# A change to a kernel

A Trainium2 kernel in raw Bass. Each change is traced through the code before it is run; then its result is given, and at the end why.

## The inputs

The reference program's inputs, by name, type and shape:

~~~text
x: float32 [8, 256, 128]
ctx_1024: float32 [8, 256, 128]
mask_BxSxS2_bf1: bool [8, 256, 256]
L0_attn_mem: float32 [64, 128]
L0_attn_wq: float32 [128, 128]
L0_attn_wk: float32 [128, 128]
L0_attn_wv: float32 [128, 128]
L0_attn_wo: float32 [128, 128]
L0_attn_w1: float32 [512, 128]
L0_attn_b1: float32 [512]
L0_attn_w2: float32 [128, 512]
L0_attn_b2: float32 [128]
L0_attn_lin1: float32 [128, 128]
L0_attn_lin2: float32 [128, 128]
L0_attn_alpha: float32 []
L0_attn_theta: float32 []
L0_xattn_wq: float32 [128, 128]
L0_xattn_bq: float32 [128]
L0_xattn_wk: float32 [128, 128]
L0_xattn_bk: float32 [128]
L0_xattn_wv: float32 [128, 128]
L0_xattn_bv: float32 [128]
L0_xattn_wo: float32 [128, 128]
L0_xattn_bo: float32 [128]
L0_ffn_router_w: float32 [8, 128]
L0_ffn_w1: float32 [8, 128, 512]
L0_ffn_w2: float32 [8, 512, 128]
L1_attn_W_Q: float32 [128, 128]
L1_attn_W_K: float32 [128, 128]
L1_attn_W_V: float32 [128, 128]
L1_xattn_igate_w: float32 [8, 384]
L1_xattn_igate_b: float32 [8]
L1_xattn_fgate_w: float32 [8, 384]
L1_xattn_fgate_b: float32 [8]
L1_xattn_out_w: float32 [128]
L1_ffn_gate_w: float32 [8, 128]
L1_ffn_gate_b: float32 [8]
L1_ffn_expert_w: float32 [8, 128, 128]
L1_ffn_expert_b: float32 [8, 128]
~~~

## The kernel

This version passes the check below. Parts that the changes do not touch are left out, as marked.

~~~python
from contextlib import ExitStack
import concourse.bass as bass
from concourse import mybir
F32 = mybir.dt.float32
BF16 = mybir.dt.bfloat16
U8 = mybir.dt.uint8
U32 = mybir.dt.uint32
ALU = mybir.AluOpType
ACT = mybir.ActivationFunctionType
AX = mybir.AxisListType
P = 128
B, S, D = 8, 256, 128
NB = 2
STEPS = B // NB
T = NB * S
NC = T // P
QC = S // P
M = 64
KW = M + S
HID = 512
FC = HID // P
H0, DH0 = 4, 32
WIN = 64
KB = P + WIN
H1, DH1 = 16, 8
E = 8
CAP = int(1.25 * B * S * 2 / E) + 1
H2, DH2 = 8, 16
EPS = 1e-5
NEG = -float(2 ** 100)
TERMS = [(0, 0), (0, 1), (0, 2), (1, 0), (1, 1), (2, 0)]
class Signal:
    def __init__(self, sem, per=1, primed=0):
        self.sem, self.per, self.primed = sem, per, primed
    def at(self, step, n=None):
        return self.sem, step * self.per + (self.per if n is None else n) + self.primed
    def before(self, step):
        return self.sem, step * self.per + self.primed
    def prime(self, eng):
        eng.sem_inc(self.sem, self.primed)
def wait_apart(eng, passed, sem, value):
    eng.wait_ge(sem, value)
    eng.sem_inc(passed.sem, 1)
class Chain:
    def __init__(self, eng, links, step):
        self.eng, self.links, self.step, self.n = eng, links, step, 0
    def link(self, ins, apart=None):
        self.n += 1
        ins.then_inc(self.links.sem, 1)
        if apart:
            wait_apart(self.eng, apart, *self.links.at(self.step, self.n))
        else:
            self.eng.wait_ge(*self.links.at(self.step, self.n))
    def close(self):
        assert self.n == self.links.per, (self.links.sem, self.n)
def decoder_kernel(nc, a, out, parts_dram):
    with ExitStack() as ctx:
        def sb(name, shape, dt=F32, scope=ctx):
            return scope.enter_context(nc.sbuf_tensor(name, shape, dt))
        def signal(name, per=1, primed=0):
            return Signal(ctx.enter_context(nc.semaphore(name)), per, primed)
        bank = [ctx.enter_context(nc.psum_tensor(f"bank{i}", [P, 512], F32)) for i in range(8)]
        square = ["L0_attn_wqT", "L0_attn_wkT", "L0_attn_wvT", "L0_attn_woT", "L0_attn_lin1T", "L0_attn_lin2T",
                  "L0_xattn_wqT", "L0_xattn_wkT", "L0_xattn_wvT", "L0_xattn_woT",
                  "L1_attn_W_Q", "L1_attn_W_K", "L1_attn_W_V"]
# ... lines 66 to 103 left out
        eps = sb("eps", [P, 1])
        vT_all = sb("vT_all", [P, STEPS * T])
        hT = sb("hT", [P, FC, T + M])
        load_w = signal("load_w", 16)
        passed = signal("passed")
        const_ready = signal("const_ready")
        zeros_made = signal("zeros_made", 6)
# ... lines 111 to 113 left out
        xin_loaded = signal("xin_loaded", 16)
        xtok_loaded = signal("xtok_loaded", 16)
        mem_qk = signal("mem_qk")
        mem_q_done = signal("mem_q_done")
# ... lines 118 to 124 left out
        NU = NB * QC + 1
# ... lines 126 to 142 left out
        zd_ready = signal("zd_ready", NC + 1, primed=1)
# ... lines 144 to 147 left out
        grads_ready = signal("grads_ready", NC + 1, primed=1)
        grads_added = signal("grads_added", 1, primed=1)
        dve_a = signal("dve_a", 2 * NU + 1 + 3 * (NC + 1))
        act_a = signal("act_a", NC + 1)
        upd_pe = signal("upd_pe")
        upd_dve = signal("upd_dve")
        updated = signal("updated")
        q_stack = sb("q_stack", [P, H1 // 2, T], BF16)
        k_stack = sb("k_stack", [P, H1 // 2, 2, T], BF16)
        v_aug = sb("v_aug", [P, NC, H1, 32])
        neg_max = sb("neg_max", [96, S], BF16)
        seen = sb("seen", [P, E])
# ... lines 160 to 166 left out
        x_in_used = signal("x_in_used", primed=1)
        ctx_used = signal("ctx_used", primed=1)
# ... lines 169 to 172 left out
        lin1 = signal("lin1")
        lin_ready = signal("lin_ready")
        g_ready = signal("g_ready", 2)
        merged = signal("merged")
        merged_tr = signal("merged_tr")
        LN = 6
        var_ready = signal("var_ready", LN)
        rstd_ready = signal("rstd_ready", LN)
        x_norm = signal("x_norm", LN * NC)
# ... lines 182 to 190 left out
        q_parts_ready = signal("q_parts_ready", 3)
        k_saved = signal("k_saved", 16)
        q_saved = [signal(f"q_saved{j}", 16) for j in range(3)]
        q_stacked = signal("q_stacked", 16 * 12)
        k_stacked = signal("k_stacked", 16 * 12)
        v_aug_ready = signal("v_aug_ready")
        XU = NB * H1
# ... lines 198 to 203 left out
        G = 4
# ... lines 205 to 241 left out
        MU = NB * H2
        DEEP = 3
# ... lines 244 to 252 left out
        fl_ready = signal("fl_ready")
        fmax_ready = signal("fmax_ready")
        fe_ready = signal("fe_ready")
        FU = NC * 2
        f_ready = signal("f_ready", FU)
        f_act = signal("f_act", FU, primed=1)
        f_added = signal("f_added", FU, primed=1)
        out_saved = signal("out_saved", 16, primed=16)
        fb_ready = signal("fb_ready")
        dve_b = signal("dve_b", 90)
        pool_b = signal("pool_b", 2)
        scope_a = ExitStack()
        xin = sb("xin", [P, NB, KW], scope=scope_a)
        xtok = sb("xtok", [P, NC + 1, P], scope=scope_a)
        qT_mem = sb("qT_mem", [P, M], scope=scope_a)
# ... lines 268 to 295 left out
        X = sb("X", [P, NC, P], scope=scope_b)
        XT = sb("XT", [P, T], scope=scope_b)
        Y = sb("Y", [P, NC, P], scope=scope_b)
        R = sb("R", [P, NC, P], scope=scope_b)
        bn = sb("bn", [P, NC, 6], scope=scope_b)
        mv = sb("mv", [P, NC, 2], scope=scope_b)
        deviation = sb("deviation", [P, NC], scope=scope_b)
        rstd = sb("rstd", [P, NC], scope=scope_b)
# ... lines 304 to 329 left out
        fgate = sb("fgate", [P, NB, E], scope=scope_b)
        stage = ExitStack()
        memT = sb("memT", [P, T], scope=stage)
        g1 = sb("g1", [P, T], scope=stage)
# ... lines 334 to 365 left out
        cT = sb("cT", [P, 2, 4, S + P], scope=stage)
        o5 = add_q[:].rearrange("p (b g) s -> p b g s", b=NB)
        den = sb("den", [P, NC, H2], scope=stage)
        hh = o_tok[:].rearrange("p c (h d) -> p c h d", d=DH2)
        hm = sb("hm", [P, 2, NC * H2], scope=stage)
        hrs = sb("hrs", [P, NC * H2], scope=stage)
        gl_act = cT[:].rearrange("p g j s -> p (g j s)")[:, 0:1024].rearrange("p (n f) -> p n f", n=2)
        stage.close()
        stage = ExitStack()
        fb_row = sb("fb_row", [1, 1, E * P], scope=stage)
# ... lines 376 to 380 left out
        def s_banks(u):
            return (bank[5], bank[6]) if u % 2 == 0 else (bank[0], bank[2])
        v_banks = (bank[4], bank[7])
        mlp_banks = (bank[5], bank[6], bank[3], bank[4])
        def zd_banks(c):
            return ((bank[5], bank[6]), (bank[4], bank[2]), (bank[7], bank[1]))[c % 3]
        def q_bank(b, h):
            return bank[4 + h % 4] if b == 0 else bank[4 + h % 2]
        def m_banks(n):
            return ((bank[4], bank[6]), (bank[5], bank[7]), (bank[0], bank[1]))[n % DEEP]
        def k_bank(b, h):
            return bank[6 + h % 2] if b == 0 else bank[4 + h % 4]
        loads_w = [(w[n][:], a[n]) for n in square] + [
            (w1T[:], a["L0_attn_w1T"]), (w2[:], a["L0_attn_w2"]),
            (w2T[:], a["L0_attn_w2T"].rearrange("(k p) d -> p k d", p=P)),
            (b1[:], a["L0_attn_b1_cols"]),
            (b2[:], a["L0_attn_b2"].unsqueeze(1)),
            (b1_rows[:], a["L0_attn_b1"].partition_broadcast(P)),
            (rate[:, 0:1], a["L0_attn_alpha"].partition_broadcast(P)),
            (rate[:, 1:2], a["L0_attn_theta"].partition_broadcast(P)),
            (xtok[0:M, NC, :], a["L0_attn_mem"]),
            (xin[:, 0, 0:M], a["L0_attn_memT"]),
            (xin[:, 1, 0:M], a["L0_attn_memT"]),
        ]
        late_w = [
            (router[:], a["L0_ffn_router_wT"]),
# ... lines 407 to 420 left out
                late_w.append((gates_b[r, :], a[f"L1_xattn_{gate_name}_b"].unsqueeze(1)))
                late_w.append((gates_w[:, b, :, r], a[f"L1_xattn_{gate_name}_wT"].rearrange("(j p) e -> p j e", p=P)))
        late_loaded = signal("late_loaded")
        def of_heads(n, part, s):
            return parts_dram[n, part].rearrange("(p s d) t -> s d p t", s=2, d=DH1)[s]
        @block.sync
        def _(sp):
            out_saved.prime(sp)
            for dst, src in loads_w:
                sp.dma_start(dst, src).then_inc(load_w.sem, 16)
            with sp.Fori(0, STEPS) as i:
                sp.wait_ge(*zd_ready.before(i))
                sp.dma_start(xin[:, :, M:KW], a["xT"][:, bass.ds(i * T, T)].rearrange("d (b t) -> d b t", b=NB)).then_inc(xin_loaded.sem, 16)
                sp.wait_ge(*grads_ready.before(i))
                sp.dma_start(xtok[:, 0:NC, :], a["x"].rearrange("b s d -> (b s) d")[bass.ds(i * T, T), :].rearrange("(c p) d -> p c d", p=P)).then_inc(xtok_loaded.sem, 16)
            sp.wait_ge(*updated.at(0))
            def load(i):
                rows = bass.ds(i * T, T)
                sp.wait_ge(*x_in_used.before(i))
                sp.dma_start(xT_in[:], a["xT"][:, rows]).then_inc(b_x_loaded.sem, 16)
                sp.dma_start(x_in[:], a["x"].rearrange("b s d -> (b s) d")[rows, :].rearrange("(c p) d -> p c d", p=P)).then_inc(b_x_loaded.sem, 16)
                sp.wait_ge(*ctx_used.before(i))
                sp.dma_start(ctxT[:], a["ctxT"][:, rows]).then_inc(b_ctx_loaded.sem, 16)
                sp.dma_start(ctx_tok[:], a["ctx_1024"].rearrange("b s d -> (b s) d")[rows, :].rearrange("(c p) d -> p c d", p=P)).then_inc(b_ctx_loaded.sem, 16)
                sp.dma_start(mask_q[:], a["mask_BxSxS2_bf1"].rearrange("b q k -> (b q) k")[rows, :].rearrange("(c p) k -> p c k", p=P)).then_inc(b_ctx_loaded.sem, 16)
                sp.dma_start(mask_k[:], a["maskT"].rearrange("b k q -> (b k) q")[rows, :].rearrange("(c p) q -> p c q", p=P)).then_inc(b_ctx_loaded.sem, 16)
                for h in range(H2):
                    r = slice(DH2 * h, DH2 * h + DH2)
                    sp.dma_start(kpad2[r, h, :], a["ctxT"][r, rows]).then_inc(b_ctx_loaded.sem, 16)
            def stack(i):
                sp.wait_ge(*k_parts_ready.at(i))
                sp.dma_start(parts_dram[0].rearrange("j d t -> d j t"), k_parts[:]).then_inc(k_saved.sem, 16)
                sp.wait_ge(*k_saved.at(i))
                for s in range(2):
                    for r, (_, part) in enumerate(TERMS):
                        sp.dma_start(k_stack[64 * s + DH1 * r:64 * s + DH1 * (r + 1), :, s, :], of_heads(0, part, s)).then_inc(k_stacked.sem, 16)
                for j in range(3):
                    sp.wait_ge(*q_parts_ready.at(i, j + 1))
                    sp.dma_start(parts_dram[1, j], q_parts[:, j, :]).then_inc(q_saved[j].sem, 16)
                for j in range(3):
                    sp.wait_ge(*q_saved[j].at(i))
                    for r in [r for r, term in enumerate(TERMS) if term[0] == j]:
                        for s in range(2):
                            sp.dma_start(q_stack[64 * s + DH1 * r:64 * s + DH1 * (r + 1)], of_heads(1, j, s)).then_inc(q_stacked.sem, 16)
            def save(i):
                sp.wait_ge(*x_norm.at(i))
                sp.dma_start(out.rearrange("b s d -> (b s) d")[bass.ds(i * T, T), :].rearrange("(c p) d -> p c d", p=P), Y[:]).then_inc(out_saved.sem, 16)
            load(0)
            with sp.Fori(0, STEPS - 1) as i:
                stack(i)
                load(i + 1)
                save(i)
            stack(STEPS - 1)
            save(STEPS - 1)
            sp.wait_ge(*out_saved.before(STEPS))
        @block.gpsimd
        def _(pool):
            bias_summed.prime(pool)
            def select(made, tile, op, fill, base, pattern, channel):
                made.link(pool.affine_select(out=tile, in_=tile, compare_op=op, fill=fill, base=base,
                                             pattern=pattern, channel_multiplier=channel))
# ... lines 482 to 528 left out
            with pool.Fori(0, STEPS) as i:
# ... lines 530 to 532 left out
                pool_chain.link(pool.tensor_copy(k_parts[:, 1, :], kr))
                pool.tensor_tensor(k_parts[:, 2, :], kr, k_parts[:, 1, :], ALU.subtract).then_inc(k_parts_ready.sem, 1)
                wait_apart(pool, passed, *b_ctx_loaded.at(i))
                pool.tensor_scalar(add_q[:], mask_q[:], -1.0, -NEG, ALU.add, ALU.mult)
                pool.tensor_scalar(add_k[:], mask_k[:], -1.0, -NEG, ALU.add, ALU.mult).then_inc(masks_ready.sem, 1)
                pool.wait_ge(*x_norm.at(i, NC))
                pool.tensor_tensor(R[:], X[:], x_bo_rows[:].unsqueeze(1).to_broadcast([P, NC, P]), ALU.add).then_inc(x_plus.sem, 1)
                pool.wait_ge(*x_norm.at(i, 2 * NC))
                pool.tensor_tensor(R[:], X[:], X[:], ALU.add).then_inc(x_twice.sem, 1)
                pool.tensor_scalar(v2_aug[:, :, :, 0:DH2], ctx_tok[:].rearrange("p c (h d) -> p c h d", h=H2), float(DH2) ** -0.5, None, ALU.mult).then_inc(v2_ready.sem, 1)
                pool_chain.close()
        @block.tensor
        def _(pe):
            for primed in (grads_ready, zd_ready):
                primed.prime(pe)
            pe.wait_ge(load_w.sem, 16 * len(loads_w))
            pe.wait_ge(*const_ready.at(0))
            pe.matmul(bank[1][:, 0:M], w["L0_attn_wqT"][:], xin[:, 0, 0:M], start=True, stop=True)
            pe.matmul(bank[1][:, M:2 * M], w["L0_attn_wkT"][:], xin[:, 0, 0:M], start=True, stop=True).then_inc(mem_qk.sem, 1)
            pe.wait_ge(*mem_q_done.at(0))
            pe.wait_ge(*mem_k_done.at(0))
            with pe.Fori(0, STEPS) as i:
                pe.wait_ge(*xin_loaded.at(i))
                pe.matmul(bank[5][:], w["L0_attn_wqT"][:], xin[:, :, M:KW], start=True, stop=True)
                pe.matmul(bank[6][:], w["L0_attn_wkT"][:], xin[:, :, M:KW], start=True, stop=True).then_inc(qk_ready.sem, 1)
                for b in range(NB):
                    for j, (k0, n) in enumerate([(0, P), (P, P), (2 * P, M)]):
# ... lines 560 to 565 left out
                def scores(u):
                    b, c = units[u]
                    if u >= 2:
                        pe.wait_ge(*max_a.at(i, u - 1))
                    for h in range(H0):
                        dst = s_banks(u)[h // 2]
                        col = (h % 2) * KB
                        if c is None:
                            last = pe.matmul(dst[0:M, col:col + M], qT_mem[:], kpad[:, h, 0, 0:M], start=True, stop=True)
                        else:
                            last = pe.matmul(dst[:, col:col + KB], qT[:, b * S + c * P:b * S + (c + 1) * P],
                                             kpad[:, h, b, c * P:c * P + KB], start=True, stop=True)
                    last.then_inc(scores_a.sem, 1)
                def transposes(u):
                    b, c = units[u]
                    if u == 0:
                        pe.wait_ge(*v_copied.at(i))
                    else:
                        pe.wait_ge(*pTa_copied.at(i, u))
                        pe.wait_ge(*pTb_copied.at(i, u))
                    wait_apart(pe, passed, *norm_a.at(i, u + 1))
                    s = u % 2
                    for h in range(H0):
                        if c is None:
                            last = pe.transpose(bank[3][0:M, h * P:h * P + M], probs[0:M, s, h, 0:M], ident[0:M, 0:M])
                        else:
                            pe.transpose(bank[3][:, h * P:(h + 1) * P], probs[:, s, h, 0:P], ident[:])
                            last = pe.transpose(bank[4][0:WIN, h * P:(h + 1) * P], probs[:, s, h, P:KB], ident[:])
                    last.then_inc(pT_a.sem, 1)
                def outputs(u):
                    b, c = units[u]
                    s = u % 2
                    pe.wait_ge(*pTb_copied.at(i, u + 1))
                    wait_apart(pe, passed, *pTa_copied.at(i, u + 1))
                    for h in range(H0):
                        r = slice(DH0 * h, DH0 * h + DH0)
                        if c is None:
                            last = pe.matmul(bank[1][r, 0:M], vtok[0:M, 0, 0, r], probsT_a[0:M, s, h * P:h * P + M], start=True, stop=True)
                        else:
                            dst = bank[7][r, (b * QC + c) * P:(b * QC + c + 1) * P]
                            pe.matmul(dst, vtok[:, b, c, r], probsT_a[:, s, h * P:(h + 1) * P], start=True, stop=False)
                            last = pe.matmul(dst, vtok[0:WIN, b, c + 1, r], probsT_b[:, s, h * P:(h + 1) * P], start=False, stop=True)
                    last.then_inc(pv_a.sem, 1)
# ... lines 609 to 614 left out
                        scores(u + 2)
                    transposes(u)
                    outputs(u)
                pe.wait_ge(*max_a.at(i))
                for k in range(FC):
                    pe.matmul(mlp_banks[k][:], w1T[:, k * P:(k + 1) * P], xin[:, :, M:KW], start=True, stop=True).then_inc(zT_a.sem, 1)
                pe.wait_ge(*oT_copied.at(i))
                pe.matmul(bank[0][:], w["L0_attn_woT"][:], oT[:, 0:T], start=True, stop=True).then_inc(swa_ready.sem, 1)
# ... lines 623 to 638 left out
                def z_and_dh(c):
                    n = P if c < NC else M
                    zb, db = zd_banks(c)
                    if c >= 3:
                        pe.wait_ge(*dz_ready.at(i, c - 2))
                    x_c = xin[:, c // QC, M + (c % QC) * P:M + (c % QC + 1) * P] if c < NC else xin[:, 0, 0:M]
                    pe.matmul(zb[0:n], x_c, w1T[:], start=True, stop=True)
                    pe.matmul(db[0:n], eT[:, c * P:c * P + n], w2[:], start=True, stop=True).then_inc(zd_ready.sem, 1)
# ... lines 647 to 662 left out
                last = pe.transpose(bank[4][:, k * P:(k + 1) * P], grad2[:, k * P:(k + 1) * P], ident[:])
            last.then_inc(upd_pe.sem, 1)
            pe.wait_ge(*updated.at(0))
            pe.wait_ge(*fb_ready.at(0))
            pe.wait_ge(late_loaded.sem, 16 * len(late_w))
            with pe.Fori(0, STEPS) as i:
                def x_transpose(n):
                    for c in range(NC):
                        pe.wait_ge(*x_norm.at(i, (n - 1) * NC + c + 1))
                        last = pe.transpose(bank[7][:, c * P:(c + 1) * P], X[:, c, :], ident[:])
                    last.then_inc(x_tr.sem, 1)
                    pe.wait_ge(*xt_ready.at(i, n))
# ... lines 675 to 700 left out
                def scores_q(b, h):
                    n = b * H1 + h
                    if b == 0 and h >= 4:
                        pe.wait_ge(*s_read.at(i, n - 3))
                    if b > 0 and h >= 2:
                        pe.wait_ge(*s_read.at(i, n - 1))
                    for c in range(QC):
                        last = pe.matmul(q_bank(b, h)[:, c * S:(c + 1) * S],
                                         q_stack[:, h // 2, b * S + c * P:b * S + (c + 1) * P],
                                         k_stack[:, h // 2, h % 2, b * S:(b + 1) * S], start=True, stop=True)
                    last.then_inc(s_ready.sem, 1)
                def maxima_T(b):
                    pe.wait_ge(*s_read.at(i, (b + 1) * H1))
                    for c in range(QC):
                        last = pe.transpose(bank[3][0:H1, c * P:(c + 1) * P], mx[:, c, :], ident[:])
                    last.then_inc(mx_tr.sem, 1)
# ... lines 717 to 729 left out
                def values(b, g):
                    pe.wait_ge(*exp_ready.at(i, b * H1 + 4 * g + 4))
                    for c in range(QC):
                        for j in range(4):
                            last = pe.matmul(bank[g // 2][32 * j:32 * j + 32, (g % 2) * S:(g % 2 + 1) * S],
                                             v_aug[:, b * QC + c, 4 * g + j, :], pT[:, g % 2, j, c, :],
                                             start=(c == 0), stop=(c == QC - 1))
                    last.then_inc(pv_ready.sem, 1)
                def outputs_T(b):
                    pe.wait_ge(*o_copied.at(i, 2 * b + 2))
                    if b > 0:
                        pe.wait_ge(*o_tok_ready.at(i, b))
                    for g in range(G):
                        for c in range(QC):
                            last = pe.transpose(bank[2 + c][:, g * P:(g + 1) * P], o_heads[:, g, c * P:(c + 1) * P], ident[:])
                    last.then_inc(o_tr.sem, 1)
# ... lines 746 to 779 left out
                def up(n):
                    e, k = n // FC, n % FC
                    if n >= 4:
                        pe.wait_ge(*he_ready.at(i, n - 3))
                    pe.matmul(bank[4 + n % 4][:], moe_w1[:, e, k * P:(k + 1) * P], XT[:], start=True, stop=True).then_inc(up_ready.sem, 1)
                def down(e):
                    pe.wait_ge(*he_ready.at(i, (e + 1) * FC))
                    if e >= 2:
                        pe.wait_ge(*down_added.at(i, e - 1))
                    for c in range(NC):
                        for k in range(FC):
                            last = pe.matmul(bank[2 + e % 2][:, c * P:(c + 1) * P], he[:, e % 2, k, c * P:(c + 1) * P],
                                             moe_w2[:, e, k, :], start=(k == 0), stop=(k == FC - 1))
                    last.then_inc(down_ready.sem, 1)
# ... lines 794 to 836 left out
                def gate_products(j):
                    for b in range(NB):
                        last = pe.matmul(bank[0][0:32 + NB * H2, 0:S], gates_w[:, b, j, :], (XT if j == 0 else ctxT)[:, b * S:(b + 1) * S],
                                         start=(j == 1 and b == 0), stop=(j == 0 and b == NB - 1))
                    return last
# ... lines 842 to 847 left out
                GR = NB * H2
# ... lines 849 to 868 left out
                def mixed(n):
                    b, g = n // 2, n % 2
                    pe.wait_ge(*c_ready.at(i, 4 * n + 4))
                    for c, lo, q0, width in ((0, 0, 0, S), (1, S, P, P)):
                        for j in range(4):
                            last = pe.matmul(bank[2 + b][32 * j:32 * j + 32, g * S + q0:g * S + q0 + width],
                                             v2_aug[:, b * QC + c, 4 * g + j, :], cT[:, g, j, lo:lo + width],
                                             start=(c == 0), stop=(c == 1))
                    last.then_inc(pv2_ready.sem, 1)
# ... lines 878 to 888 left out
                            last = pe.transpose(bank[b][:, (c * 2 + g) * P:(c * 2 + g + 1) * P], o5[:, b, g, c * P:(c + 1) * P], ident[:])
                last.then_inc(o5_tr.sem, 1)
                x_transpose(5)
                pe.wait_ge(*rep_ready.at(i))
                for b in range(NB):
                    last = pe.matmul(bank[0][:, b * E:(b + 1) * E], pooled_rep[:, b, :], ffn_gw[:], start=True, stop=True)
                last.then_inc(fl_ready.sem, 1)
                for n in range(FU):
                    c, half = n // 2, n % 2
                    if n >= 4:
                        pe.wait_ge(*f_act.at(i, n - 3))
                    pe.matmul(bank[4 + n % 4][:], XT[:, c * P:(c + 1) * P], ffn_w[:, half * 512:(half + 1) * 512], start=True, stop=False)
                    pe.matmul(bank[4 + n % 4][:], row_sel[:], fb_parts[:, half * 512:(half + 1) * 512], start=False, stop=True).then_inc(f_ready.sem, 1)
        @block.scalar
        def _(act):
            f_act.prime(act)
            act.wait_ge(*sums_zero.at(0))
            for dst, src in late_w:
                act.dma_start(dst, src).then_inc(late_loaded.sem, 16)
            act.wait_ge(*mem_qk.at(0))
            act.copy(qT_mem[:], bank[1][:, 0:M]).then_inc(mem_q_done.sem, 1)
            with act.Fori(0, STEPS) as i:
                act.wait_ge(*qk_ready.at(i))
                act.copy(qT[:], bank[5][:]).then_inc(q_copied.sem, 1)
                for h in range(2, H0):
                    r = slice(DH0 * h, DH0 * h + DH0)
# ... lines 915 to 919 left out
                def exponentials(u):
                    n, keys, s = (M, M, u % 2) if units[u][1] is None else (P, KB, u % 2)
                    act.wait_ge(*max_a.at(i, u + 1))
                    for h in range(H0):
                        last = act.activation(probs[0:n, s, h, 0:keys], probs[0:n, s, h, 0:keys], ACT.Exp,
                                              bias=stats[0:n, s, 4 + h:5 + h], scale=float(DH0) ** -0.5,
                                              accum_out=stats[0:n, s, 8 + h:9 + h])
                    last.then_inc(exp_a.sem, 1)
# ... lines 928 to 954 left out
                for c in range(NC + 1):
# ... lines 956 to 959 left out
                    chain.link(act.activation(sg[0:n, s], zt[0:n, s], ACT.Tanh, scale=0.5))
                    act.activation(sg[0:n, s], sg[0:n, s], ACT.Copy, scale=0.5, bias=0.5).then_inc(sg_ready.sem, 1)
                chain.close()
            with act.Fori(0, STEPS) as i:
                def root(n):
                    act.wait_ge(*var_ready.at(i, n))
                    act.activation(deviation[:], mv[:, :, 1], ACT.Sqrt, bias=eps[:, 0:1]).then_inc(rstd_ready.sem, 1)
                def x_copy(n):
                    root(n)
                    act.wait_ge(*x_tr.at(i, n))
                    act.copy(XT[:], bank[7][:]).then_inc(xt_ready.sem, 1)
# ... lines 971 to 978 left out
                act.activation(g1[:], bank[3][:], ACT.Tanh, scale=0.5).then_inc(g_ready.sem, 1)
                act.wait_ge(*lin_ready.at(i))
                act.activation(g2[:], bank[4][:], ACT.Tanh, scale=0.5).then_inc(g_ready.sem, 1)
                act.wait_ge(*k_parts_ready.at(i))
                x_copy(1)
                for b in range(NB):
                    for h in range(H1):
# ... lines 986 to 1047 left out
                act.activation(fe[:], fl[:], ACT.Exp).then_inc(fe_ready.sem, 1)
                for n in range(FU):
                    act.wait_ge(*f_ready.at(i, n + 1))
                    if n >= 2:
                        act.wait_ge(*f_added.at(i, n - 1))
                    act.activation(gl_act[:, n % 2], bank[4 + n % 4][:], ACT.Gelu).then_inc(f_act.sem, 1)
                root(6)
        @block.vector
        def _(dve):
            for primed in (grads_added, f_added, x_in_used, ctx_used):
                primed.prime(dve)
            for t in (gates_w, dz_sum, e_sum, grad1, grad2):
                last = dve.memset(t[:], 0.0)
# ... lines 1061 to 1088 left out
                def normalise(u):
                    n, keys, s = (M, M, u % 2) if units[u][1] is None else (P, KB, u % 2)
                    dve.wait_ge(*exp_a.at(i, u + 1))
                    chain.link(dve.reciprocal(stats[0:n, s, 12:16], stats[0:n, s, 8:12]))
                    dve.tensor_tensor(probs[0:n, s, :, 0:keys], probs[0:n, s, :, 0:keys],
                                      stats[0:n, s, 12:16].unsqueeze(2).to_broadcast([n, H0, keys]), ALU.mult).then_inc(norm_a.sem, 1)
# ... lines 1095 to 1115 left out
                def biased(c):
                    n, s = (P if c < NC else M), c % 2
                    dve.wait_ge(*zd_ready.at(i, c + 1))
                    dve.tensor_tensor(zt[0:n, s], zd_banks(c)[0][0:n], b1_rows[0:n], ALU.add).then_inc(z_biased.sem, 1)
# ... lines 1120 to 1154 left out
            pro.link(dve.tensor_copy(fb_m[:], fb_row[:, 0]))
            dve.tensor_copy(fb_parts[32:33, :], fb_m[:])
            dve.tensor_tensor(fb_parts[64:65, :], fb_row[:, 0], fb_m[:], ALU.subtract).then_inc(fb_ready.sem, 1)
            with dve.Fori(0, STEPS) as i:
                chain = Chain(dve, dve_b, i)
                def layernorm(n, dst):
                    for c in range(NC):
                        last = dve.bn_stats(bn[:, c, :], R[:, c, :])
                    chain.link(last, passed)
                    for c in range(NC):
                        last = dve.bn_aggr(mv[:, c, :], bn[:, c, :])
                    last.then_inc(var_ready.sem, 1)
                    dve.wait_ge(*rstd_ready.at(i, n))
                    chain.link(dve.reciprocal(rstd[:], deviation[:]))
                    for c in range(NC):
                        dve.tensor_scalar(dst[:, c, :], R[:, c, :], mv[:, c, 0:1], rstd[:, c:c + 1], ALU.subtract, ALU.mult).then_inc(x_norm.sem, 1)
                dve.wait_ge(*v_b.at(i))
                dve.tensor_tensor(v_aug[:, :, :, 0:DH1], bank[0][:].rearrange("p (c h d) -> p c h d", c=NC, h=H1),
                                  x_bv_rows[:].rearrange("p (h d) -> p h d", h=H1).unsqueeze(1).to_broadcast([P, NC, H1, DH1]), ALU.add).then_inc(v_aug_ready.sem, 1)
                dve.wait_ge(*out_mem.at(i))
                dve.tensor_scalar(memT[:], bank[2][:], b2_new[:, 0:1], None, ALU.add).then_inc(memT_ready.sem, 1)
                dve.wait_ge(*g_ready.at(i, 1))
                dve.scalar_tensor_tensor(g1[:], g1[:], 1.0, vT_all[:, bass.ds(i * T, T)], ALU.add, ALU.mult)
                dve.wait_ge(*g_ready.at(i))
                chain.link(dve.scalar_tensor_tensor(g2[:], g2[:], 1.0, memT[:], ALU.add, ALU.mult))
                dve.tensor_tensor(g1[:], g1[:], g2[:], ALU.add).then_inc(merged.sem, 1)
                dve.wait_ge(*merged_tr.at(i))
                r_done = dve.scalar_tensor_tensor(R[:], bank[5][:].rearrange("p (c d) -> p c d", c=NC), 0.5, x_in[:], ALU.mult, ALU.add)
                r_done.then_inc(x_in_used.sem, 1)
                dve.wait_ge(*x_in_used.at(i))
                layernorm(1, X)
                dve.wait_ge(*q_b.at(i))
# ... lines 1187 to 1277 left out
                GR = NB * H2
# ... lines 1279 to 1345 left out
                chain.link(dve.tensor_reduce(fs[:, 0, :], fgate[:], AX.X, ALU.add))
                chain.link(dve.reciprocal(fs[:, 1, :], fs[:, 0, :]))
                chain.link(dve.tensor_tensor(fgate[:], fgate[:], fs[:, 1, :].unsqueeze(2).to_broadcast([P, NB, E]), ALU.mult))
                for n in range(FU):
                    c, half = n // 2, n % 2
                    b = c // QC
                    dve.wait_ge(*f_act.at(i, n + 1))
                    for j in range(4):
                        e = 4 * half + j
                        first = n % 2 == 0 and j == 0
                        ins = dve.scalar_tensor_tensor(R[:, c, :], gl_act[:, n % 2, j * P:(j + 1) * P], fgate[:, b, e:e + 1],
                                                       X[:, c, :] if first else R[:, c, :], ALU.mult, ALU.add)
                        if j < 3:
                            chain.link(ins)
                    ins.then_inc(f_added.sem, 1)
                    dve.wait_ge(*f_added.at(i, n + 1))
                dve.wait_ge(*out_saved.before(i))
                layernorm(6, Y)
                chain.close()
_TRANSPOSED = {"L0_attn_" + n + "T": "L0_attn_" + n for n in ("wq", "wk", "wv", "wo", "lin1", "lin2", "w1", "w2", "mem")}
_TRANSPOSED.update({"L0_xattn_" + n + "T": "L0_xattn_" + n for n in ("wq", "wk", "wv", "wo")})
_TRANSPOSED.update({"L0_ffn_router_wT": "L0_ffn_router_w", "L1_xattn_igate_wT": "L1_xattn_igate_w",
                    "L1_xattn_fgate_wT": "L1_xattn_fgate_w", "L1_ffn_gate_wT": "L1_ffn_gate_w"})
_PLAIN = ["x", "ctx_1024", "mask_BxSxS2_bf1", "L0_attn_mem", "L0_attn_w2", "L0_attn_b1", "L0_attn_b2",
# ... lines 1370 to 1372 left out
def kernel(**inputs):
# ... lines 1374 to 1389 left out
    for name, value in laid.items():
        value = _np.ascontiguousarray(value)
        arrays[f"in_{name}_dram"] = value
        args[name] = nc.dram_tensor(f"in_{name}_dram", value.shape, _mybir.dt.from_np(value.dtype), kind="ExternalInput").ap()
    out = nc.dram_tensor("out_0_dram", (B, S, D), _mybir.dt.float32, kind="ExternalOutput").ap()
    parts_dram = nc.dram_tensor("parts_dram", (2, 3, D, T), _mybir.dt.bfloat16, kind="Internal").ap()
# ... lines 1396 to 1399 left out
~~~

## The check

Each version is built for the chip and then run in the instruction-level simulator with its race detector on. The run must end, and the outputs must be finite and agree with the reference within bounds. A version can fail by a data race, a semaphore race, a deadlock, NaN or inf, wrong values, a read of memory that it has not written, or a refusal by the build. The simulator fills memory that was never written with NaN and refuses most reads of bytes that still belong to an earlier tile.

## Change 1, to the kernel above

~~~diff
--- before.py
+++ after.py
@@ -51,6 +51,12 @@
             wait_apart(self.eng, apart, *self.links.at(self.step, self.n))
         else:
             self.eng.wait_ge(*self.links.at(self.step, self.n))
+    def mark(self, ins):
+        self.n += 1
+        ins.then_inc(self.links.sem, 1)
+        return self.n
+    def wait(self, n):
+        self.eng.wait_ge(*self.links.at(self.step, n))
     def close(self):
         assert self.n == self.links.per, (self.links.sem, self.n)
 def decoder_kernel(nc, a, out, parts_dram):
@@ -104,7 +110,8 @@
         eps = sb("eps", [P, 1])
         vT_all = sb("vT_all", [P, STEPS * T])
         hT = sb("hT", [P, FC, T + M])
-        load_w = signal("load_w", 16)
+        first_loaded = signal("first_loaded")
+        load_w = signal("load_w")
         passed = signal("passed")
         const_ready = signal("const_ready")
         zeros_made = signal("zeros_made", 6)
@@ -152,8 +159,9 @@
         upd_pe = signal("upd_pe")
         upd_dve = signal("upd_dve")
         updated = signal("updated")
-        q_stack = sb("q_stack", [P, H1 // 2, T], BF16)
-        k_stack = sb("k_stack", [P, H1 // 2, 2, T], BF16)
+        SR = 2 * DH1 * len(TERMS)
+        q_stack = sb("q_stack", [SR, H1 // 2, T], BF16)
+        k_stack = sb("k_stack", [SR, H1 // 2, 2, T], BF16)
         v_aug = sb("v_aug", [P, NC, H1, 32])
         neg_max = sb("neg_max", [96, S], BF16)
         seen = sb("seen", [P, E])
@@ -191,7 +199,7 @@
         q_parts_ready = signal("q_parts_ready", 3)
         k_saved = signal("k_saved", 16)
         q_saved = [signal(f"q_saved{j}", 16) for j in range(3)]
-        q_stacked = signal("q_stacked", 16 * 12)
+        q_stacked = signal("q_stacked", 16 * len(TERMS))
         k_stacked = signal("k_stacked", 16 * 12)
         v_aug_ready = signal("v_aug_ready")
         XU = NB * H1
@@ -253,13 +261,16 @@
         fl_ready = signal("fl_ready")
         fmax_ready = signal("fmax_ready")
         fe_ready = signal("fe_ready")
-        FU = NC * 2
+        f_units = [(2 * cc + c, half) for cc in range(NC // 2) for half in range(2) for c in range(2)]
+        FU = len(f_units)
         f_ready = signal("f_ready", FU)
         f_act = signal("f_act", FU, primed=1)
-        f_added = signal("f_added", FU, primed=1)
-        out_saved = signal("out_saved", 16, primed=16)
+        f_added = signal("f_added", FU // 2)
+        out_saved = signal("out_saved", 16, primed=32)
         fb_ready = signal("fb_ready")
-        dve_b = signal("dve_b", 90)
+        r_zero = signal("r_zero")
+        dve_last = signal("dve_last", 2)
+        dve_b = signal("dve_b", 94)
         pool_b = signal("pool_b", 2)
         scope_a = ExitStack()
         xin = sb("xin", [P, NB, KW], scope=scope_a)
@@ -369,7 +380,7 @@
         hh = o_tok[:].rearrange("p c (h d) -> p c h d", d=DH2)
         hm = sb("hm", [P, 2, NC * H2], scope=stage)
         hrs = sb("hrs", [P, NC * H2], scope=stage)
-        gl_act = cT[:].rearrange("p g j s -> p (g j s)")[:, 0:1024].rearrange("p (n f) -> p n f", n=2)
+        gl_act = cT[:].rearrange("p g j s -> p (g j s)")[:, 0:2048].rearrange("p (n f) -> p n f", n=4)
         stage.close()
         stage = ExitStack()
         fb_row = sb("fb_row", [1, 1, E * P], scope=stage)
@@ -390,7 +401,11 @@
             return ((bank[4], bank[6]), (bank[5], bank[7]), (bank[0], bank[1]))[n % DEEP]
         def k_bank(b, h):
             return bank[6 + h % 2] if b == 0 else bank[4 + h % 4]
-        loads_w = [(w[n][:], a[n]) for n in square] + [
+        first_w = [(w[n][:], a[n]) for n in square[:3]] + [
+            (xin[:, 0, 0:M], a["L0_attn_memT"]),
+            (xin[:, 1, 0:M], a["L0_attn_memT"]),
+        ]
+        loads_w = [(w[n][:], a[n]) for n in square[3:]] + [
             (w1T[:], a["L0_attn_w1T"]), (w2[:], a["L0_attn_w2"]),
             (w2T[:], a["L0_attn_w2T"].rearrange("(k p) d -> p k d", p=P)),
             (b1[:], a["L0_attn_b1_cols"]),
@@ -399,8 +414,6 @@
             (rate[:, 0:1], a["L0_attn_alpha"].partition_broadcast(P)),
             (rate[:, 1:2], a["L0_attn_theta"].partition_broadcast(P)),
             (xtok[0:M, NC, :], a["L0_attn_mem"]),
-            (xin[:, 0, 0:M], a["L0_attn_memT"]),
-            (xin[:, 1, 0:M], a["L0_attn_memT"]),
         ]
         late_w = [
             (router[:], a["L0_ffn_router_wT"]),
@@ -421,18 +434,26 @@
                 late_w.append((gates_b[r, :], a[f"L1_xattn_{gate_name}_b"].unsqueeze(1)))
                 late_w.append((gates_w[:, b, :, r], a[f"L1_xattn_{gate_name}_wT"].rearrange("(j p) e -> p j e", p=P)))
         late_loaded = signal("late_loaded")
-        def of_heads(n, part, s):
-            return parts_dram[n, part].rearrange("(p s d) t -> s d p t", s=2, d=DH1)[s]
+        def of_heads(n, part):
+            return parts_dram[n, part].rearrange("(p f) t -> f p t", f=2 * DH1)
         @block.sync
         def _(sp):
             out_saved.prime(sp)
+            for dst, src in first_w:
+                sp.dma_start(dst, src).then_inc(first_loaded.sem, 16)
+            def load_xin(i):
+                sp.dma_start(xin[:, :, M:KW], a["xT"][:, bass.ds(i * T, T)].rearrange("d (b t) -> d b t", b=NB)).then_inc(xin_loaded.sem, 16)
+            def load_xtok(i):
+                sp.dma_start(xtok[:, 0:NC, :], a["x"].rearrange("b s d -> (b s) d")[bass.ds(i * T, T), :].rearrange("(c p) d -> p c d", p=P)).then_inc(xtok_loaded.sem, 16)
+            load_xin(0)
             for dst, src in loads_w:
                 sp.dma_start(dst, src).then_inc(load_w.sem, 16)
-            with sp.Fori(0, STEPS) as i:
-                sp.wait_ge(*zd_ready.before(i))
-                sp.dma_start(xin[:, :, M:KW], a["xT"][:, bass.ds(i * T, T)].rearrange("d (b t) -> d b t", b=NB)).then_inc(xin_loaded.sem, 16)
-                sp.wait_ge(*grads_ready.before(i))
-                sp.dma_start(xtok[:, 0:NC, :], a["x"].rearrange("b s d -> (b s) d")[bass.ds(i * T, T), :].rearrange("(c p) d -> p c d", p=P)).then_inc(xtok_loaded.sem, 16)
+            load_xtok(0)
+            with sp.Fori(0, STEPS - 1) as i:
+                sp.wait_ge(*zd_ready.at(i))
+                load_xin(i + 1)
+                sp.wait_ge(*grads_ready.at(i))
+                load_xtok(i + 1)
             sp.wait_ge(*updated.at(0))
             def load(i):
                 rows = bass.ds(i * T, T)
@@ -453,17 +474,17 @@
                 sp.wait_ge(*k_saved.at(i))
                 for s in range(2):
                     for r, (_, part) in enumerate(TERMS):
-                        sp.dma_start(k_stack[64 * s + DH1 * r:64 * s + DH1 * (r + 1), :, s, :], of_heads(0, part, s)).then_inc(k_stacked.sem, 16)
+                        lo = (2 * r + s) * DH1
+                        sp.dma_start(k_stack[lo:lo + DH1, :, s, :], of_heads(0, part)[DH1 * s:DH1 * (s + 1)]).then_inc(k_stacked.sem, 16)
                 for j in range(3):
                     sp.wait_ge(*q_parts_ready.at(i, j + 1))
                     sp.dma_start(parts_dram[1, j], q_parts[:, j, :]).then_inc(q_saved[j].sem, 16)
                 for j in range(3):
                     sp.wait_ge(*q_saved[j].at(i))
                     for r in [r for r, term in enumerate(TERMS) if term[0] == j]:
-                        for s in range(2):
-                            sp.dma_start(q_stack[64 * s + DH1 * r:64 * s + DH1 * (r + 1)], of_heads(1, j, s)).then_inc(q_stacked.sem, 16)
+                        sp.dma_start(q_stack[2 * DH1 * r:2 * DH1 * (r + 1)], of_heads(1, j)).then_inc(q_stacked.sem, 16)
             def save(i):
-                sp.wait_ge(*x_norm.at(i))
+                sp.wait_ge(*x_norm.at(i + 1, NC))
                 sp.dma_start(out.rearrange("b s d -> (b s) d")[bass.ds(i * T, T), :].rearrange("(c p) d -> p c d", p=P), Y[:]).then_inc(out_saved.sem, 16)
             load(0)
             with sp.Fori(0, STEPS - 1) as i:
@@ -535,9 +556,9 @@
                 wait_apart(pool, passed, *b_ctx_loaded.at(i))
                 pool.tensor_scalar(add_q[:], mask_q[:], -1.0, -NEG, ALU.add, ALU.mult)
                 pool.tensor_scalar(add_k[:], mask_k[:], -1.0, -NEG, ALU.add, ALU.mult).then_inc(masks_ready.sem, 1)
-                pool.wait_ge(*x_norm.at(i, NC))
+                pool.wait_ge(*x_norm.at(i, 2 * NC))
                 pool.tensor_tensor(R[:], X[:], x_bo_rows[:].unsqueeze(1).to_broadcast([P, NC, P]), ALU.add).then_inc(x_plus.sem, 1)
-                pool.wait_ge(*x_norm.at(i, 2 * NC))
+                pool.wait_ge(*x_norm.at(i, 3 * NC))
                 pool.tensor_tensor(R[:], X[:], X[:], ALU.add).then_inc(x_twice.sem, 1)
                 pool.tensor_scalar(v2_aug[:, :, :, 0:DH2], ctx_tok[:].rearrange("p c (h d) -> p c h d", h=H2), float(DH2) ** -0.5, None, ALU.mult).then_inc(v2_ready.sem, 1)
                 pool_chain.close()
@@ -545,12 +566,12 @@
         def _(pe):
             for primed in (grads_ready, zd_ready):
                 primed.prime(pe)
-            pe.wait_ge(load_w.sem, 16 * len(loads_w))
-            pe.wait_ge(*const_ready.at(0))
+            pe.wait_ge(first_loaded.sem, 16 * len(first_w))
             pe.matmul(bank[1][:, 0:M], w["L0_attn_wqT"][:], xin[:, 0, 0:M], start=True, stop=True)
             pe.matmul(bank[1][:, M:2 * M], w["L0_attn_wkT"][:], xin[:, 0, 0:M], start=True, stop=True).then_inc(mem_qk.sem, 1)
             pe.wait_ge(*mem_q_done.at(0))
             pe.wait_ge(*mem_k_done.at(0))
+            pe.wait_ge(*const_ready.at(0))
             with pe.Fori(0, STEPS) as i:
                 pe.wait_ge(*xin_loaded.at(i))
                 pe.matmul(bank[5][:], w["L0_attn_wqT"][:], xin[:, :, M:KW], start=True, stop=True)
@@ -615,6 +636,7 @@
                         scores(u + 2)
                     transposes(u)
                     outputs(u)
+                pe.wait_ge(load_w.sem, 16 * len(loads_w))
                 pe.wait_ge(*max_a.at(i))
                 for k in range(FC):
                     pe.matmul(mlp_banks[k][:], w1T[:, k * P:(k + 1) * P], xin[:, :, M:KW], start=True, stop=True).then_inc(zT_a.sem, 1)
@@ -663,12 +685,11 @@
                 last = pe.transpose(bank[4][:, k * P:(k + 1) * P], grad2[:, k * P:(k + 1) * P], ident[:])
             last.then_inc(upd_pe.sem, 1)
             pe.wait_ge(*updated.at(0))
-            pe.wait_ge(*fb_ready.at(0))
             pe.wait_ge(late_loaded.sem, 16 * len(late_w))
             with pe.Fori(0, STEPS) as i:
                 def x_transpose(n):
                     for c in range(NC):
-                        pe.wait_ge(*x_norm.at(i, (n - 1) * NC + c + 1))
+                        pe.wait_ge(*x_norm.at(i, n * NC + c + 1))
                         last = pe.transpose(bank[7][:, c * P:(c + 1) * P], X[:, c, :], ident[:])
                     last.then_inc(x_tr.sem, 1)
                     pe.wait_ge(*xt_ready.at(i, n))
@@ -889,12 +910,12 @@
                             last = pe.transpose(bank[b][:, (c * 2 + g) * P:(c * 2 + g + 1) * P], o5[:, b, g, c * P:(c + 1) * P], ident[:])
                 last.then_inc(o5_tr.sem, 1)
                 x_transpose(5)
+                pe.wait_ge(*fb_ready.at(0))
                 pe.wait_ge(*rep_ready.at(i))
                 for b in range(NB):
                     last = pe.matmul(bank[0][:, b * E:(b + 1) * E], pooled_rep[:, b, :], ffn_gw[:], start=True, stop=True)
                 last.then_inc(fl_ready.sem, 1)
-                for n in range(FU):
-                    c, half = n // 2, n % 2
+                for n, (c, half) in enumerate(f_units):
                     if n >= 4:
                         pe.wait_ge(*f_act.at(i, n - 3))
                     pe.matmul(bank[4 + n % 4][:], XT[:, c * P:(c + 1) * P], ffn_w[:, half * 512:(half + 1) * 512], start=True, stop=False)
@@ -902,11 +923,11 @@
         @block.scalar
         def _(act):
             f_act.prime(act)
+            act.wait_ge(*mem_qk.at(0))
+            act.copy(qT_mem[:], bank[1][:, 0:M]).then_inc(mem_q_done.sem, 1)
             act.wait_ge(*sums_zero.at(0))
             for dst, src in late_w:
                 act.dma_start(dst, src).then_inc(late_loaded.sem, 16)
-            act.wait_ge(*mem_qk.at(0))
-            act.copy(qT_mem[:], bank[1][:, 0:M]).then_inc(mem_q_done.sem, 1)
             with act.Fori(0, STEPS) as i:
                 act.wait_ge(*qk_ready.at(i))
                 act.copy(qT[:], bank[5][:]).then_inc(q_copied.sem, 1)
@@ -960,10 +981,12 @@
                     chain.link(act.activation(sg[0:n, s], zt[0:n, s], ACT.Tanh, scale=0.5))
                     act.activation(sg[0:n, s], sg[0:n, s], ACT.Copy, scale=0.5, bias=0.5).then_inc(sg_ready.sem, 1)
                 chain.close()
+            def roots(i, n):
+                act.wait_ge(*var_ready.at(i, n + 1))
+                act.activation(deviation[:], mv[:, :, 1], ACT.Sqrt, bias=eps[:, 0:1]).then_inc(rstd_ready.sem, 1)
             with act.Fori(0, STEPS) as i:
                 def root(n):
-                    act.wait_ge(*var_ready.at(i, n))
-                    act.activation(deviation[:], mv[:, :, 1], ACT.Sqrt, bias=eps[:, 0:1]).then_inc(rstd_ready.sem, 1)
+                    roots(i, n)
                 def x_copy(n):
                     root(n)
                     act.wait_ge(*x_tr.at(i, n))
@@ -979,6 +1002,7 @@
                 act.activation(g1[:], bank[3][:], ACT.Tanh, scale=0.5).then_inc(g_ready.sem, 1)
                 act.wait_ge(*lin_ready.at(i))
                 act.activation(g2[:], bank[4][:], ACT.Tanh, scale=0.5).then_inc(g_ready.sem, 1)
+                root(0)
                 act.wait_ge(*k_parts_ready.at(i))
                 x_copy(1)
                 for b in range(NB):
@@ -1048,13 +1072,13 @@
                 act.activation(fe[:], fl[:], ACT.Exp).then_inc(fe_ready.sem, 1)
                 for n in range(FU):
                     act.wait_ge(*f_ready.at(i, n + 1))
-                    if n >= 2:
-                        act.wait_ge(*f_added.at(i, n - 1))
-                    act.activation(gl_act[:, n % 2], bank[4 + n % 4][:], ACT.Gelu).then_inc(f_act.sem, 1)
-                root(6)
+                    if n >= 4:
+                        act.wait_ge(*f_added.at(i, n // 2 - 1))
+                    act.activation(gl_act[:, n % 4], bank[4 + n % 4][:], ACT.Gelu).then_inc(f_act.sem, 1)
+            roots(STEPS, 0)
         @block.vector
         def _(dve):
-            for primed in (grads_added, f_added, x_in_used, ctx_used):
+            for primed in (grads_added, x_in_used, ctx_used):
                 primed.prime(dve)
             for t in (gates_w, dz_sum, e_sum, grad1, grad2):
                 last = dve.memset(t[:], 0.0)
@@ -1155,19 +1179,26 @@
             pro.link(dve.tensor_copy(fb_m[:], fb_row[:, 0]))
             dve.tensor_copy(fb_parts[32:33, :], fb_m[:])
             dve.tensor_tensor(fb_parts[64:65, :], fb_row[:, 0], fb_m[:], ALU.subtract).then_inc(fb_ready.sem, 1)
+            def statistics(chain):
+                for c in range(NC):
+                    last = dve.bn_stats(bn[:, c, :], R[:, c, :])
+                chain.link(last, passed)
+                for c in range(NC):
+                    last = dve.bn_aggr(mv[:, c, :], bn[:, c, :])
+                last.then_inc(var_ready.sem, 1)
+            def normalised(chain, i, n, dst):
+                dve.wait_ge(*rstd_ready.at(i, n + 1))
+                chain.link(dve.reciprocal(rstd[:], deviation[:]))
+                for c in range(NC):
+                    dve.tensor_scalar(dst[:, c, :], R[:, c, :], mv[:, c, 0:1], rstd[:, c:c + 1], ALU.subtract, ALU.mult).then_inc(x_norm.sem, 1)
+            dve.memset(R[:], 0.0).then_inc(r_zero.sem, 1)
+            dve.wait_ge(*r_zero.at(0))
             with dve.Fori(0, STEPS) as i:
                 chain = Chain(dve, dve_b, i)
                 def layernorm(n, dst):
-                    for c in range(NC):
-                        last = dve.bn_stats(bn[:, c, :], R[:, c, :])
-                    chain.link(last, passed)
-                    for c in range(NC):
-                        last = dve.bn_aggr(mv[:, c, :], bn[:, c, :])
-                    last.then_inc(var_ready.sem, 1)
-                    dve.wait_ge(*rstd_ready.at(i, n))
-                    chain.link(dve.reciprocal(rstd[:], deviation[:]))
-                    for c in range(NC):
-                        dve.tensor_scalar(dst[:, c, :], R[:, c, :], mv[:, c, 0:1], rstd[:, c:c + 1], ALU.subtract, ALU.mult).then_inc(x_norm.sem, 1)
+                    statistics(chain)
+                    normalised(chain, i, n, dst)
+                statistics(chain)
                 dve.wait_ge(*v_b.at(i))
                 dve.tensor_tensor(v_aug[:, :, :, 0:DH1], bank[0][:].rearrange("p (c h d) -> p c h d", c=NC, h=H1),
                                   x_bv_rows[:].rearrange("p (h d) -> p h d", h=H1).unsqueeze(1).to_broadcast([P, NC, H1, DH1]), ALU.add).then_inc(v_aug_ready.sem, 1)
@@ -1178,6 +1209,8 @@
                 dve.wait_ge(*g_ready.at(i))
                 chain.link(dve.scalar_tensor_tensor(g2[:], g2[:], 1.0, memT[:], ALU.add, ALU.mult))
                 dve.tensor_tensor(g1[:], g1[:], g2[:], ALU.add).then_inc(merged.sem, 1)
+                dve.wait_ge(out_saved.sem, 16 * i + 16)
+                normalised(chain, i, 0, Y)
                 dve.wait_ge(*merged_tr.at(i))
                 r_done = dve.scalar_tensor_tensor(R[:], bank[5][:].rearrange("p (c d) -> p c d", c=NC), 0.5, x_in[:], ALU.mult, ALU.add)
                 r_done.then_inc(x_in_used.sem, 1)
@@ -1346,22 +1379,26 @@
                 chain.link(dve.tensor_reduce(fs[:, 0, :], fgate[:], AX.X, ALU.add))
                 chain.link(dve.reciprocal(fs[:, 1, :], fs[:, 0, :]))
                 chain.link(dve.tensor_tensor(fgate[:], fgate[:], fs[:, 1, :].unsqueeze(2).to_broadcast([P, NB, E]), ALU.mult))
-                for n in range(FU):
-                    c, half = n // 2, n % 2
-                    b = c // QC
-                    dve.wait_ge(*f_act.at(i, n + 1))
+                for n in range(0, FU, 2):
+                    dve.wait_ge(*f_act.at(i, n + 2))
+                    marks = [None, None]
                     for j in range(4):
-                        e = 4 * half + j
-                        first = n % 2 == 0 and j == 0
-                        ins = dve.scalar_tensor_tensor(R[:, c, :], gl_act[:, n % 2, j * P:(j + 1) * P], fgate[:, b, e:e + 1],
-                                                       X[:, c, :] if first else R[:, c, :], ALU.mult, ALU.add)
-                        if j < 3:
-                            chain.link(ins)
+                        for u in range(2):
+                            c, half = f_units[n + u]
+                            e = 4 * half + j
+                            if j > 0:
+                                chain.wait(marks[u])
+                            ins = dve.scalar_tensor_tensor(R[:, c, :], gl_act[:, (n + u) % 4, j * P:(j + 1) * P], fgate[:, c // QC, e:e + 1],
+                                                           X[:, c, :] if e == 0 else R[:, c, :], ALU.mult, ALU.add)
+                            if j < 3 or u == 0:
+                                marks[u] = chain.mark(ins)
                     ins.then_inc(f_added.sem, 1)
-                    dve.wait_ge(*f_added.at(i, n + 1))
-                dve.wait_ge(*out_saved.before(i))
-                layernorm(6, Y)
+                    dve.wait_ge(*f_added.at(i, n // 2 + 1))
                 chain.close()
+            chain = Chain(dve, dve_last, 0)
+            dve.wait_ge(out_saved.sem, 16 * STEPS + 16)
+            statistics(chain)
+            normalised(chain, STEPS, 0, Y)
 _TRANSPOSED = {"L0_attn_" + n + "T": "L0_attn_" + n for n in ("wq", "wk", "wv", "wo", "lin1", "lin2", "w1", "w2", "mem")}
 _TRANSPOSED.update({"L0_xattn_" + n + "T": "L0_xattn_" + n for n in ("wq", "wk", "wv", "wo")})
 _TRANSPOSED.update({"L0_ffn_router_wT": "L0_ffn_router_w", "L1_xattn_igate_wT": "L1_xattn_igate_w",
~~~

### Trace

1. Hunks in order.
- `Chain` gains `mark` and `wait`.
- `first_loaded` is new, and `load_w` loses its `per`.
- `q_stack` and `k_stack` shrink to SR = 2*8*6 = 96 partitions. `q_stacked` counts 16*6.
- `f_units` is new. `f_added` becomes FU//2 and unprimed, `out_saved` is primed with 32, `r_zero` and `dve_last` are added, and `dve_b` becomes 94.
- `gl_act` grows to four slots inside `cT`.
- Loads are split into `first_w` and `loads_w`, and `of_heads` loses `s`.
- SP peels loads 0, restacks the heads, and `save(i)` waits one trip later.
- Pool and PE `x_norm` indices shift by one layernorm.
- PE waits for `load_w` and `fb_ready` later.
- ACT copies `qT_mem` earlier, gains `root(0)`, loses `root(6)`, and ends with `roots(STEPS, 0)`.
- DVE zeroes R, defers the last layernorm into the next trip, and pairs the final units.

2. First loads. `first_w` holds 3 weights and 2 memT copies, so the wait is 16*5 = 80. The first PE products read wqT, wkT and `xin[:, 0, 0:M]`, all in that list; wvT is there too. `w1T` is read after the new `load_w` wait, and `biased` reads `b1_rows` only after `zd_ready`, which PE raises after that wait. `load_xin(0)` writes columns M:KW, apart from 0:M. `zd_ready.at(i)` equals the former `before(i + 1)`, so later loads keep their guard. ACT's `qT_mem` copy needs only `mem_qk`, which needs only those loads, so no cycle forms. Prologue readers in left-out lines cannot be checked.

3. Stacks. The DRAM row is p*16+f with f = 8s+d, as before. K rows start at (2r+s)*8, and q rows 16r..16r+15 carry f directly, so q row 16r+8s+d meets k row (2r+s)*8+d. For r=5 the q rows are 80..95, the last of 96. The q DMA has shapes [16, 8, 512] on both sides. Increments are 3+2+1 = 6 DMAs, 96 in total, matching the signal. K still uses 12. Zeros for the other head come from a left-out initialisation; every q row is now written. K=96 starting at partition 0 is legal for the array.

4. Layernorm counts. Is each index still met? Per trip there is one norm to Y and five to X: 6*4 = 24 `x_norm`, 6 `var_ready`, 6 `rstd_ready`. The X norm number n ends at (n+1)*4; PE waits n*4+c+1, and Pool waits 8 and 12. ACT's root(n) waits at n+1, and DVE reads rstd at n+1. At the end `statistics` raises `var_ready` to 4*6+1 = 25, `roots(4, 0)` waits for 25, and `x_norm` reaches 100. `save(3)` waits for 4*24+4 = 100. It agrees.

5. Output buffer. `out_saved` starts at 32. Trip 0 waits for 16 and trip 1 for 32, both met by priming. Trip 2 waits for 48, which needs save(0), the reader of trip 1's Y. The tail waits for 80, which is saves 0 to 2. SP's end wait is 64+32 = 96, four saves. Trip 0 writes a meaningless Y that no save picks up.

6. Could delaying `save(i)` deadlock? It needs DVE's normalisation 0 of trip i+1, which needs v_b, out_mem, g_ready and root(0). `load(i + 1)` is issued before `save(i)`. `stack(i + 1)` feeds scores, which use q after X from layernorm 1, later than normalisation 0. ACT runs root(0) before its `k_parts_ready` wait. No printed line closes a cycle.

7. R, bn, mv and deviation. `dve.memset(R[:], 0.0)` is followed by a wait for r_zero. `deviation` for the first statistics finds R = 0, so the value is sqrt(1e-5), finite. ACT overwrites `deviation` for layernorm 1 only after `var_ready` number 2, which DVE issues after its reciprocal 0 was waited for. Could R's memset hit live first-phase bytes? The update tail ran through `upd_pe`, and DVE consumed ACT's results. A closing Pool access is in left-out lines.

8. Final units. `f_units` = (0,0),(1,0),(0,1),(1,1),(2,0),(3,0),(2,1),(3,1). ACT n=4,5 wait for pair 1 added and n=6,7 for pair 2 added, and they reuse slots 0,1 and 2,3. PE n=4 waits for f_act unit 1, so bank 4 is free. DVE pair n waits for f_act n+2. For each u, step j waits for its own mark of j-1. At half 1, j=0 reads R after `dve.wait_ge(*f_added.at(i, n // 2 + 1))`. Marks per pair are 3*2+1 = 7. The old code had 8*3 = 24 links, now 28, so 90+4 = 94. Layernorm links stay 12. `dve_last` gets 2. `gl_act` takes 2048 of 3072 elements of `cT`, whose readers in `mixed` finished before.

9. Removed `root(6)`. It made ACT wait for DVE's last reads of `gl_act` before trip i+1. Now ACT may write `g1` in trip i+1 while DVE reads slots 2,3 of trip i. Do they share bytes? `g1` is at bytes 2048..4095 of its stage. `cT` is in a later stage behind tensors in left-out lines, so its offset is unknown. The waits before `g1` are also left out. The step stays open and shows no fault by itself.

10. Moved `fb_ready`. `fb_row` takes E*P*4 = 4096 bytes at the start of its stage. With the first stage's base reused, those bytes are memT and `g1`. DVE writes memT itself, after its wait for `r_zero`, whose memset follows those reads. ACT's `g1` write of trip 0 formerly followed `fb_ready` through PE. Now that order must come from PE's wait before `lin1`, or from where `updated` stands relative to the fb copies. Both are in left-out lines. The later read of `fb_parts` is still ordered by the moved wait, since `row_sel` products come after it.

11. Weighing. All counts agree: 94, 100, 96 and 80. The printed dependencies are complete, with no cycle, no wrong index and no illegal shape. The two reuse questions of steps 9 and 10 are the riskiest; either would give a data race, but no printed line establishes the overlap together with missing order. The riskiest new access that can be closed is Y's deferred rewrite, closed by `dve.wait_ge(out_saved.sem, 16 * i + 16)`. The forecast is a narrow pass, with a data race as the alternative.

Verdict before the run: it passes the check (chance of passing: 57 in 100).

### Result

The version failed with a data race.

~~~text
RaceCondition: Single-core race (core 0)
WRITE(g1) without proper synchronization with prior op READ(fb_row) which is DVE instruction #400, but this WRITE is only synchronized with DVE instructions through #395.
Prior Instruction I-2740 : DVE TensorTensor out=[dt.bfloat16@fb_parts_set+65536:[[1024, 1], [1, 1024]]] in=[dt.float32@fb_row_set:[[1024, 1], [1, 1024]], dt.bfloat16@fb_m_set:[[1024, 1], [1, 1024]]] op=AluOpType.subtract  update:S[fb_ready]++1
Current Instruction I-2023 : ACT Activation wait:S[lin1]>=R[Activation_tmp_1998] out=[dt.float32@g1_set:[[512, 128], [1, 512]]] in=[dt.float32@bank3_set:[[512, 128], [1, 512]], 0, 0.5, 0] func=ActivationFunctionType.Tanh  update:S[g_ready]++1
~~~

## Trying a fix

Step 10 found it: ACT's `g1` Tanh, waiting only on `lin1`, knows DVE through #395, while the subtract reading `fb_row` is #400 and raises `fb_ready`. ACT needs that order itself; waiting before its second loop supplies it and keeps PE's wait moved.

~~~diff
--- before.py
+++ after.py
@@ -982,4 +982,5 @@
                     act.activation(sg[0:n, s], sg[0:n, s], ACT.Copy, scale=0.5, bias=0.5).then_inc(sg_ready.sem, 1)
                 chain.close()
+            act.wait_ge(*fb_ready.at(0))
             def roots(i, n):
                 act.wait_ge(*var_ready.at(i, n + 1))
~~~

ACT starts its second loop only after the final `fb_row` read, so trip 0's `g1` and `g2` writes are ordered. DVE raises `fb_ready` before its own loop, so no cycle is visible, and no count or allocation changes. PE keeps its later wait before `fb_parts` is used. The main risk is step 9: a later trip's `g1` write may meet `gl_act` reads, since `root(6)` is gone and the offset of `cT` is unprinted. Chance of passing: 76 in 100.

The patched version failed with a data race.

~~~text
RaceCondition: Single-core race (core 0)
WRITE(R) without proper synchronization with prior op READ(R) which is DVE instruction #416, but this WRITE is only synchronized with DVE instructions through #415.
Prior Instruction I-2803 : DVE TensorScalarPtr wait:S[dve_b]>=R[DVE_tmp_2800] out=[dt.float32@Y_set:[[512, 128], [1, 128]]] in=[dt.float32@R_set:[[512, 128], [1, 128]], dt.float32@mv_set:[[8, 128], [1, 1]], dt.float32@rstd_set:[[4, 128], [1, 1]]] op0=AluOpType.subtract reverse0=False op1=AluOpType.mult reverse1=False apply_transpose=False is_tensor_scalar_addr=False is_scalar_tensor_tensor=False is_tensor_tensor_scan=False negate_second_output=False  update:S[x_norm]++1
[cut]
~~~

### A second try, on top of the first

The run shows the `g1` and `fb_row` race gone and a hidden one behind it. DVE #416 reads `R` and writes `Y`; its `dve_b` wait follows the `reciprocal` link, so it is likely the first of the NC `tensor_scalar` of `normalised(chain, i, 0, Y)`. The message is cut before the writer. The next printed write of `R` is `r_done`. It waits for `merged_tr`, but DVE raised `merged` before these reads, so that wait orders none of them and knowledge stops at #415. The change put the `Y` normalisation there. DVE must wait for `x_norm` NC of this trip before rewriting `R`, and that also covers `mv` and `rstd`. Removing `root(6)` left the same kind of gap: ACT ends a trip without the last two `f_added` counts. Whether `g1` shares bytes with `gl_act` rests on left-out lines, so a wait there is likely needed.

~~~diff
--- before.py
+++ after.py
@@ -1077,4 +1077,5 @@
                         act.wait_ge(*f_added.at(i, n // 2 - 1))
                     act.activation(gl_act[:, n % 4], bank[4 + n % 4][:], ACT.Gelu).then_inc(f_act.sem, 1)
+                act.wait_ge(*f_added.at(i))
             roots(STEPS, 0)
         @block.vector
@@ -1213,4 +1214,5 @@
                 dve.wait_ge(out_saved.sem, 16 * i + 16)
                 normalised(chain, i, 0, Y)
+                dve.wait_ge(*x_norm.at(i, NC))
                 dve.wait_ge(*merged_tr.at(i))
                 r_done = dve.scalar_tensor_tensor(R[:], bank[5][:].rearrange("p (c d) -> p c d", c=NC), 0.5, x_in[:], ALU.mult, ALU.add)
~~~

The first wait counts 24 per trip plus 4, exactly the increments issued just before it, so `r_done` follows every read of `R`. The second waits for 4 `f_added` per trip, which DVE raises from Gelu results already issued, so no cycle forms and later writes of ACT follow the last `gl_act` reads. No signal total or allocation changes. What remains is a third fault hidden in left-out lines, or one visible only from trip 1 on. Chance of passing: 80 in 100.

The patched version passed the check.

Both faults are cured: no race message is left, though the patched version was not run on a chip. `act.wait_ge(*f_added.at(i))` rests on a guess at left-out lines and adds order that no run showed to be needed. It gives up the overlap of ACT's next trip with DVE's last additions, which removing `root(6)` had opened. No run tested that hunk alone.

## Why change 1 failed

An overwrite must be ordered after the last read of its bytes. Before the change, PE's `pe.wait_ge(*fb_ready.at(0))` stood ahead of its second loop, and ACT inherited that order through `lin1`, which PE raises inside the loop. The change moved the wait behind `x_transpose(5)`. The Trainium skill's page "Trainium Architecture — The Big Picture" says engines run in parallel and synchronise only by semaphores, so on a chip an early `Tanh` could corrupt `fb_parts` (not run).

The second fault follows the same rule within one engine: here the check does not accept issue order alone between DVE's read and its next write, and asks for a wait or an explicit drain between them. The message is cut before its writer; that it is `r_done` is inferred from the printed order, and the added wait before `r_done` fits that. Before the change `layernorm(6, Y)` closed the trip, and DVE waited for the next trip's `g2` link, which came after those reads in its order. In the failing version that link, and `merged`, come before them, so the reads need a completion wait of their own. No run shows whether a chip would meet this second fault.

The trace in hindsight. Step 10 reached the exact place, then let it go: "Both are in left-out lines." It assumed that some other edge might replace the moved one. Among the printed lines, `fb_ready` is raised only by the last read of `fb_row`, and PE's moved wait is its only wait. PE's remaining waits before the loop, on `updated` and `late_loaded`, name neither that read nor anything shown to follow it. Step 11's "The printed dependencies are complete" was therefore false.

Step 7 asked about the memset and `deviation`, but no step asked about the next rewrite of `R` after the deferred normalisation, although both lines are printed. Step 11's claim of complete printed dependencies was false here too.

Step 9's open question about the removed `root(6)` was never a reported fault. The patched version adds a wait on `f_added` there. The counts 94, 100, 96 and 80 hold.

To carry over. When a semaphore wait moves later on one engine, list every access on other engines that was ordered through it, including accesses to tensors that share bytes with what its producer reads or writes. When a read is deferred past an increment, recheck the rewrite which that increment used to guard.
